# A change to a kernel

A Trainium2 kernel in Tile for eight cores. Each change is traced through the code before it is run; then its result is given, and at the end why.

## The inputs

From the reference program:

~~~python
kernel_name = 'mk_prb_d1_jaxref_r8_28bbe6'
~~~

The reference program's inputs, by name, type and shape, before any split over the cores:

~~~text
L0_attn_x: bfloat16 [4, 512, 256]
L0_attn_wq: bfloat16 [256, 256]
L0_attn_wk: bfloat16 [256, 256]
L0_attn_wv: bfloat16 [256, 256]
L0_attn_wo: bfloat16 [256, 256]
L0_ffn_gate_w: bfloat16 [64, 256]
L0_ffn_w_gate: bfloat16 [64, 256, 176]
L0_ffn_w_up: bfloat16 [64, 256, 176]
L0_ffn_w_down: bfloat16 [64, 176, 256]
L0_ffn_sw_gate: bfloat16 [256, 352]
L0_ffn_sw_up: bfloat16 [256, 352]
L0_ffn_sw_down: bfloat16 [352, 256]
~~~

## The kernel

This version passes the check below. Parts that the changes do not touch are left out, as marked.

~~~python
from contextlib import ExitStack
import numpy as np
import ml_dtypes
from concourse import mybir, bass
from concourse.libnrt import PhysicalAddress, get_dma_mask_from_physical, logical_to_physical_core_id
DT = mybir.dt
BF = DT.bfloat16
F32 = DT.float32
OP = mybir.AluOpType
ACT = mybir.ActivationFunctionType
GROUPS = [list(range(8))]
def input_shard_spec():
# ... lines 13 to 22 left out
def _consts():
# ... lines 24 to 29 left out
    dup = ((p[:, None] // 32 == p[None, :] // 32) & (p[:, None] % 16 == p[None, :] % 16)).astype(np.float32)
# ... lines 31 to 33 left out
    ca = np.concatenate([idperm.reshape(128, 256), dup, hsum, hsel], axis=1)
# ... lines 35 to 40 left out
    L = np.zeros((128, 4, 4, 32), np.float32)
    M = np.zeros((128, 2, 32, 4), np.float32)
# ... lines 43 to 51 left out
    cl = np.concatenate([L.reshape(128, 512).astype(bf), M.reshape(128, 256).astype(bf), mi], axis=1)
    return ca.astype(bf), kt.astype(bf), cl
class Plan:
# ... lines 55 to 59 left out
    def add(self, name, eng, dur, fn, deps=(), alloc=None, free=(), after=0.0):
        engs = eng if isinstance(eng, dict) else {eng: dur}
        t = dict(name=name, engs=engs, fn=fn, deps=list(deps), alloc=alloc, free=list(free), after=after)
# ... lines 63 to 65 left out
    def emit(self, order, engines):
        left = set(self.names)
        for item in order:
# ... lines 69 to 72 left out
            name, _, eng = name.partition("@")
            t = self.names[name]
            left.remove(name)
            if len(t["engs"]) > 1:
                t["fn"](engines[eng])
            else:
# ... lines 79 to 98 stand in the diff
    V, S, G, T, P_ = nc.vector, nc.scalar, nc.gpsimd, nc.tensor, nc.sync
    ca_np, kt_np, cl_np = _consts()
    ca_d = nc.inline_tensor(ca_np, name="cac")
    kt_d = nc.inline_tensor(kt_np, name="ktc")
    cl_d = nc.inline_tensor(cl_np, name="clc")
    x = ins["L0_attn_x"][0]
    out = outs[0].rearrange("b s d -> (b s) d")
    with ExitStack() as es:
# ... lines 107 to 127 left out
        cc = es.enter_context(tc.collective(
            replica_groups=GROUPS, sems=10,
            shared_outs=[sel_rx[:], w_rx[:], key_rx[:], xn_all[:], y_rx[0][:], y_rx[1][:],
                         f_rx[0][:], f_rx[1][:], O_rx[:]]))
        sems = list(cc.sems)
        es.enter_context(tc.manual_schedule())
        def allgather(dst, src, sem):
            inc = cc.remote_dma_broadcast_einops(dst, src, remote_sem=sem, repeat="R p f -> S p R f")
# ... lines 136 to 138 left out
        def alltoall(dst, src, sem):
            inc = cc.remote_dma_broadcast_einops(dst[:], src[:], remote_sem=sem, rearrange="R P S F -> S P R F")
# ... lines 141 to 148 left out
        cl = sb([128, 770], BF, "clt")
# ... lines 150 to 157 left out
        dup = ca[:, 256:384]
        hsum = ca[:, 384:416]
        hsel = ca[:, 416:432]
        Lc = cl[:, 0:512].rearrange("p (u s) -> p u s", u=4)
        emask = cl[:, 512:768]
        mi = cl[:, 768:770].bitcast(F32)
# ... lines 164 to 172 left out
        G.memset(ones[:, 0:128], 1.0)
        G.memset(warm[:], 0.0)
        hs = P_.partition_id() % 2
        hv = V.partition_id() % 2
        xv = x.rearrange("(h B p) f -> h p B f", h=2, B=2)
        S.dma_start(out=gw[:], in_=ins["L0_ffn_gate_w"][:, :])
        S.dma_start(out=wraw["wk"][:], in_=ins["L0_attn_wk"][:, :])
        P_.dma_start(out=xo[:], in_=xv[bass.ds(hs, 1)].rearrange("o p B f -> (o p) B f"))
        S.activation(warm[:, 1:2], warm[:, 0:1], ACT.Exp)
        S.dma_start(out=ca[:], in_=ca_d[:, :])
        sh_ = S.partition_id() % 2
        P_.dma_start(out=xp[:], in_=xv[bass.ds(1 - hs, 1)].rearrange("o p B f -> (o p) B f"))
# ... lines 185 to 194 left out
        G.affine_select(out=ident, in_=ones_, pattern=[[1, 128]], compare_op=OP.is_equal, fill=0.0,
                        base=0, channel_multiplier=-1)
        mhalf = sb([128, 4], F32, "mhalf")
        G.memset(mhalf[:], -0.5)
        tri_t = sb([128, 128], BF, "tri")
        G.affine_select(out=tri_t[:], in_=ones_, pattern=[[1, 128]], compare_op=OP.is_ge, fill=0.0,
                        base=-1, channel_multiplier=-1)
        sx = sb([128, 8, 16], BF, "sx")
        G.memset(sx[:], -0.25)
        scan_a = sb([128, 8, 16], BF, "scan_a")
        G.memset(scan_a[:], 1.0)
        G.memset(scan_a[:, :, 0:1], 0.0)
        vaug = sb([128, 4, 8, 17], BF, "vaug")
        G.memset(vaug[:, :, :, 16:17], 1.0)
        iot = sb([128, 32, 4], BF, "iot")
        G.iota(iot[:], pattern=[[1, 32], [0, 4]], base=-32, channel_multiplier=0, allow_small_or_imprecise_dtypes=True)
# ... lines 211 to 214 left out
        tl = {}
        def task(name, eng, dur, deps=(), alloc=None, free=(), after=0.0):
            def deco(fn):
                plan.add(name, eng, dur, fn, deps, alloc, free, after)
                return fn
            return deco
        def evac(eng, dst, src):
            (eng.tensor_copy if eng is V else eng.copy)(dst, src)
        def any2(a, d):
            return {"ACT": a, "DVE": d}
# ... lines 225 to 231 left out
        def _():
            tl["gwT"] = pm([128, 2, 64], BF)
            for kk in range(2):
                T.transpose(tl["gwT"][:, kk, :], gw[:, kk::2], ident_t[0:64, 0:64])
        @task("gwT_e", "DVE", .13, ["gwT_t"], free=["gwT"])
        def _():
            V.tensor_copy(gwT[:], tl["gwT"][:])
        @task("sgw", "PE", .11, ["gwT_e"], ("mm", "sgw"))
        def _():
            tl["sgw"] = pm([128, 64])
            for kk in range(2):
                T.matmul(tl["sgw"][:], ones_, gwT[:, kk, :], start=kk == 0, stop=kk == 1)
        @task("cn0", "ACT", .10, ["sgw"])
        def _():
            S.activation(cn[:, 0, :], tl["sgw"][:], ACT.Copy, scale=-1.0 / 256)
        @task("cn1", "DVE", .14, ["cn0"], free=["sgw"])
        def _():
            V.scalar_tensor_tensor(cn[:, 1, :], tl["sgw"][:], -1.0 / 256, cn[:, 0, :], op0=OP.mult, op1=OP.subtract)
# ... lines 250 to 254 left out
            def _(b=b):
                V.bn_stats(out=st["xo"][0][:, b, :], in_=xo[:, b, :])
            @task(f"st_xp{b}", "ACT", .9, ["xp"])
            def _(b=b):
                S.activation(junk[:], xp[:, b, :], ACT.Copy, accum_out=sxp[:, b, 0:1])
                S.activation(junk[:], xp[:, b, :], ACT.Square, scale=1.0 / 16, accum_out=sxp[:, b, 1:2])
        @task("ag_xo", "DVE", .35, ["st_xo0", "st_xo1"])
        def _():
            for b in range(2):
                V.bn_aggr(out=st["xo"][1][:, b, :], in_=st["xo"][0][:, b, :])
            V.tensor_scalar(st["xo"][2][:], st["xo"][1][:, :, 1], 1e-5, None, op0=OP.add)
        @task("ag_xp", "DVE", .54, ["st_xp0", "st_xp1"])
        def _():
            mean, msq = st["xp"][1][:, :, 0], st["xp"][1][:, :, 1]
            V.tensor_scalar(mean, sxp[:, :, 0], 1.0 / 256, None, op0=OP.mult)
            V.tensor_tensor(msq, mean, mean, op=OP.mult)
            V.scalar_tensor_tensor(st["xp"][2][:], sxp[:, :, 1], 1e-5, msq, op0=OP.add, op1=OP.subtract)
        for n in ("xo", "xp"):
            @task(f"pow_{n}", "POOL", .66, [f"ag_{n}"])
            def _(n=n):
                G.tensor_tensor(st[n][3][:], st[n][2][:], mhalf[:, 0:2], op=OP.pow)
            @task(f"nb_{n}", "DVE", .07, [f"pow_{n}"])
            def _(n=n):
                V.scalar_tensor_tensor(st[n][4][:], st[n][1][:, :, 0], -1.0, st[n][3][:], op0=OP.mult, op1=OP.mult)
        rso, nbo, rsp = st["xo"][3], st["xo"][4], st["xp"][3]
        xoT = sb([128, 2, 256], BF, "xoT")
        for kk in range(2):
            @task(f"xoT_t{kk}", "PE", .22, ["xo"], ("s", f"xoT{kk}"))
            def _(kk=kk):
                tl["xoT", kk] = pm([128, 256], BF)
                for b in range(2):
                    T.transpose(tl["xoT", kk][:, b * 128:(b + 1) * 128], xo[:, b, kk::2], ident)
            @task(f"xoT_e{kk}", any2(.26, .2), 0, [f"xoT_t{kk}"], free=[f"xoT{kk}"])
            def _(eng, kk=kk):
                evac(eng, xoT[:, kk, :], tl["xoT", kk][:])
        @task("logit", "PE", .64, ["xoT_e0", "xoT_e1", "cn1"], ("mm", "pl"))
# ... lines 291 to 301 left out
        nmx = sb([128, 2], F32, "nmx")
# ... lines 303 to 305 left out
        @task("ge", "DVE", .66, ["logit"])
# ... lines 307 to 313 left out
        @task("sel_x", "POOL", .06, ["ge"])
        def _():
            alltoall(sel_rx, sel_tx, sems[0])
        arrive("sel", "sel_x", .09)
        for b in range(2):
            @task(f"xno{b}", any2(.49, .26), 0, ["nb_xo", "logit"])
            def _(eng, b=b):
                if eng is V:
                    V.tensor_scalar(xn_own[:, b, :], xo[:, b, :], rso[:, b:b + 1], nbo[:, b:b + 1], op0=OP.mult, op1=OP.add)
                else:
                    S.activation(xn_own[:, b, :], xo[:, b, :], ACT.Identity, bias=nbo[:, b:b + 1], scale=rso[:, b:b + 1])
        @task("xn_x", "POOL", .06, ["xno0", "xno1", "sel_x"])
        def _():
            allgather(xn_all[:], xn_own[:].rearrange("p b f -> p (b f)"), sems[1])
        arrive("xn", "xn_x", 2.92)
# ... lines 329 to 332 left out
        @task("nmx", "DVE", .07, ["ge", "pow_xo"])
        def _():
            V.scalar_tensor_tensor(nmx[:], m8[:, :, 0], -1.0, rso[:], op0=OP.mult, op1=OP.mult)
        for b in range(2):
            @task(f"ex{b}", "ACT", .385, ["nmx", "logit"] + (["ex0"] if b else []), free=["pl"] if b else [])
            def _(b=b):
                S.activation(ex[:, b, :], tl["pl"][:, b * 64:(b + 1) * 64], ACT.Exp, bias=nmx[:, b:b + 1],
                             scale=rso[:, b:b + 1], accum_out=sm[:, b:b + 1])
        @task("w_t", "DVE", .55, ["ex0", "ex1"])
        def _():
            V.reciprocal(rsm[:], sm[:])
            for b in range(2):
                tl["w_last"] = V.scalar_tensor_tensor(
                    w_tx[:, :, b * 8:(b + 1) * 8], ex[:, b, :].rearrange("p (c e) -> p c e", e=8),
                    rsm[:, b:b + 1], sel_tx[:, :, b * 8:(b + 1) * 8], op0=OP.mult, op1=OP.mult)
        @task("w_x", "POOL", .06, ["w_t", "key_x"])
        def _():
            alltoall(w_rx, w_tx, sems[2])
            late(load_gu(0, 0, "gate"), tl["w_last"])
            late(load_gu(0, 1, "up"), tl["w_last"])
            late(P_.dma_start(out=cl[:], in_=cl_d[:, :]), tl["w_last"])
            late(load_d(0), tl["w_last"])
            late(load_gu(1, 0, "gate"), tl["w_last"])
# ... lines 356 to 358 left out
        prev = "w_x"
        for nm, d in (("wgu0", 2.18), ("cl", .6), ("wd0", 1.07), ("wgu1", 2.18), ("wd1", 1.07), ("wo", .4)):
            if prev == "w_x":
                plan.add("ld", "EVT", 1.5, lambda: None, ["w_x"])
                prev = "ld"
# ... lines 364 to 366 left out
        arrive("w", "w_x", .09)
        wT, wc = {}, {}
        for n in ("wk", "wq", "wv"):
            @task(f"{n}_mean", "ACT", .4, [n])
            def _(n=n):
                wc[n] = sb([128, 256], BF, n + "_c"), sb([128, 1], F32, n + "_mn")
                S.activation(junk[:], wraw[n][:], ACT.Copy, scale=-1.0 / 256, accum_out=wc[n][1][:])
            @task(f"{n}_c", any2(.4, .33), 0, [f"{n}_mean"])
            def _(eng, n=n):
                if eng is V:
                    V.tensor_scalar(wc[n][0][:], wraw[n][:], wc[n][1][:], None, op0=OP.add)
                else:
                    S.activation(wc[n][0][:], wraw[n][:], ACT.Identity, bias=wc[n][1][:])
        for n in ("wk", "wq"):
            @task(f"{n}_t", "PE", .43, [f"{n}_c", "ca"], ("mm", n))
            def _(n=n):
                tl[n] = pm([128, 2, 8, 2, 16], BF)
                for kk in range(2):
                    for ver in range(2):
                        T.transpose(tl[n][:, kk, :, ver, :], wc[n][0][:, kk::2], idperm[:, ver * 128:ver * 128 + 128])
            @task(f"{n}_e", any2(.48, .33), 0, [f"{n}_t"], free=[n])
            def _(eng, n=n):
                wT[n] = sb([128, 2, 256], BF, n + "T")
                evac(eng, wT[n][:].rearrange("p k c -> p (k c)"), tl[n][:].rearrange("p k h v d -> p (k h v d)"))
        wvT = sb([128, 2, 128], BF, "wvT")
        @task("wv_t", "PE", .2, ["wv_c"], ("mm", "wv"))
        def _():
            tl["wv"] = pm([128, 2, 128], BF)
            for kk in range(2):
                T.transpose(tl["wv"][:, kk, :], wc["wv"][0][:, kk::2], ident)
        @task("wv_e", any2(.26, .2), 0, ["wv_t"], free=["wv"])
        def _(eng):
            evac(eng, wvT[:], tl["wv"][:])
        kT = sb([128, 2, 512], BF, "kT")
        q12 = sb([128, 2, 512], BF, "q12")
        qd = [sb([128, 512], BF, f"qd{i}") for i in range(2)]
        rot = {"wk": kT, "wq": q12}
        raw = {}
        hcol = [[h_ * 256, (1 - h_) * 256] for h_ in (sh_, hv)]
        col = hcol[1]
        slv = [[[bass.ds(a_ * 2 + jb, 1) for jb in range(2)] for a_ in (h_, 1 - h_)] for h_ in (sh_, hv)]
        xnoT = sb([128, 2, 256], BF, "xnoT")
        xpT = sb([128, 2, 256], BF, "xpT")
        xT = [xoT, xpT]
        for nm, src, dst, dep in (("xpT", xp, xpT, ["xp"]), ("xnT", xn_own, xnoT, ["xno0", "xno1"])):
            @task(nm + "_t", "PE", .3, dep, ("mm", nm))
            def _(nm=nm, src=src):
                tl[nm] = pm([128, 2, 256], BF)
                for kk in range(2):
                    for b in range(2):
                        T.transpose(tl[nm][:, kk, b * 128:(b + 1) * 128], src[:, b, kk::2], ident)
            @task(nm + "_e", any2(.48, .33), 0, [nm + "_t"], free=[nm])
            def _(eng, nm=nm, dst=dst):
                evac(eng, dst[:], tl[nm][:])
        rsb = {n: sb([128, 2, 2], BF, n + "_rsb") for n in ("xo", "xp")}
        ktr = [sb([128, 256], BF, f"ktr{w_}") for w_ in range(2)]
        for w_, n in enumerate(("xo", "xp")):
            @task(f"rsb{w_}", "DVE", .2, [f"pow_{n}"])
            def _(n=n):
                V.tensor_copy(rsb[n][:, :, 0], st[n][3][:])
                V.tensor_tensor(rsb[n][:, :, 1], st[n][3][:], rsb[n][:, :, 0], op=OP.subtract)
# ... lines 428 to 434 left out
            @task(f"ktr{w_}", "DVE", .36, [f"rsr{w_}", "kt"], free=[f"rsr{w_}"])
            def _(w_=w_):
                V.tensor_tensor(ktr[w_][:], tl["rsr", w_][:].rearrange("p a b -> p (a b)"), kt[:, bass.ds(col[w_], 256)],
                                op=OP.mult)
        for w_ in range(2):
            for n in ("wk", "wq"):
                @task(f"{n}_p{w_}", "PE", .55, (["xpT_e"] if w_ else ["xoT_e0", "xoT_e1"]) + [f"{n}_e"],
                      ("mm", f"ps{w_}{n}"))
                def _(w_=w_, n=n):
                    tl["ps", n, w_] = pm([128, 2, 256])
                    for qp in range(2):
                        for kk in range(2):
                            T.matmul(tl["ps", n, w_][:, qp, :], wT[n][:, kk, qp * 128:(qp + 1) * 128],
                                     xT[w_][:, kk, :], start=kk == 0 and qp == 0, stop=kk == 1, skip_group_check=True)
                if not w_:
                    @task(f"{n}_v0", any2(.48, .6), 0, [f"{n}_p0"], free=["ps0" + n])
                    def _(eng, n=n):
                        raw[n] = sb([128, 2, 256], BF, n + "raw")
                        evac(eng, raw[n][:], tl["ps", n, 0][:])
                @task(f"{n}_r{w_}", "DVE", .62 if w_ else .335, [f"{n}_p1" if w_ else f"{n}_v0", f"ktr{w_}"],
                      free=["ps1" + n] if w_ else [])
                def _(w_=w_, n=n):
                    V.tensor_tensor(rot[n][:, :, bass.ds(col[w_], 256)], tl["ps", n, 1][:] if w_ else raw[n][:],
                                    ktr[w_][:].unsqueeze(1).broadcast_to([128, 2, 256]), op=OP.mult)
            @task(f"wv_p{w_}", "PE", .3, (["xpT_e"] if w_ else ["xoT_e0", "xoT_e1"]) + ["wv_e"] + (["wv_p0"] if w_ else []), None if w_ else ("mm", "pv"))
# ... lines 460 to 466 left out
            for jb in range(2):
                @task(f"wv_v{w_}{jb}", any2(.25, .2), 0,
                      [f"wv_p{w_}", "pow_xp" if w_ else "pow_xo"] + ([f"wv_v{w_ if jb else 0}{1 - jb}"] if w_ or jb else []),
                      free=["pv"] if w_ and jb else [])
                def _(eng, w_=w_, jb=jb):
                    dst = vaug[:, slv[eng is V][w_][jb], :, 0:16].rearrange("p o h d -> p (o h) d")
                    src = tl["pv"][:, 2 * w_ + jb, :].rearrange("p (h d) -> p h d", d=16)
                    rs = (rsp if w_ else rso)[:, jb:jb + 1]
                    if eng is V:
                        V.tensor_scalar(dst, src, rs, None, op0=OP.mult)
                    else:
                        S.activation(dst, src, ACT.Copy, scale=rs)
        sq = {n: sb([128, 2, 2, 256], BF, n + "_sq") for n in ("wk", "wq")}
        mxn = sb([128, 1], BF, "mxn")
        mx2 = sb([8, 2], F32, "mx2")
        thr = sb([128, 1], F32, "thr")
        G.memset(thr[:], (2 * 4 * 68.0) ** 2)
        bad = sb([128, 1], BF, "bad")
        gate = sb([128, 1], F32, "gate")
        flag_i = sb([1, 1], DT.int32, "flag_i")
        for i, n in enumerate(("wk", "wq")):
            for w_ in range(2):
                @task(f"{n}_q{w_}", any2(.52, .36), 0, [f"{n}_r0", f"{n}_r1"])
                def _(eng, n=n, w_=w_):
                    src = rot[n][:, :, bass.ds(hcol[eng is V][w_], 256)]
                    if eng is V:
                        V.tensor_tensor(sq[n][:, w_], src, src, op=OP.mult)
                    else:
                        S.activation(sq[n][:, w_], src, ACT.Square)
        for w_ in range(2):
            @task(f"nrm{w_}", "PE", .3, [f"wk_q{w_}", f"wq_q{w_}", "ca"] + (["nrm0"] if w_ else []),
                  None if w_ else ("mm", "nrm"))
            def _(w_=w_):
                if not w_:
                    tl["nrm"] = pm([128, 512])
                for i, n in enumerate(("wk", "wq")):
                    for qp in range(2):
                        g = 64 * i + 32 * qp
                        T.matmul(tl["nrm"][g:g + 32, 256 * w_:256 * w_ + 256], hsum, sq[n][:, w_, qp, :],
                                 start=w_ == 0, stop=True, tile_position=(0, g), skip_group_check=True)
        @task("nmx_", "DVE", .6, ["nrm1"], free=["nrm"])
        def _():
            V.tensor_reduce(mxn[:], tl["nrm"][:], axis=mybir.AxisListType.X, op=OP.max)
        @task("nal", "PE", .05, ["nmx_"], ("mm", "nal"))
        def _():
            tl["nal"] = pm([8, 2])
            for i in range(2):
                T.matmul(tl["nal"][:, i:i + 1], hsel[:, 8 * i:8 * i + 8], mxn[:], start=i == 0, stop=True,
                         skip_group_check=True)
        @task("nmax", "DVE", .16, ["nal"], free=["nal"])
        def _():
            V.tensor_copy(mx2[:], tl["nal"][:])
            V.scalar_tensor_tensor(bad[0:8], mx2[:, 1:2], mx2[:, 0:1], thr[0:8], op0=OP.mult, op1=OP.is_gt)
        @task("cnt", "PE", .1, ["nmax"], ("mm", "cnt"))
        def _():
            tl["cnt"] = pm([128, 1])
            T.matmul(tl["cnt"][:], ones[0:8, 0:128], bad[0:8], start=True, stop=True)
        @task("gate", "DVE", .13, ["cnt"], free=["cnt"])
        def _():
            V.tensor_scalar(gate[:], tl["cnt"][:], 0.5, None, op0=OP.is_lt)
            V.tensor_scalar(flag_i[:], tl["cnt"][0:1, :], 0.5, None, op0=OP.is_gt)
        @task("flag", "ALL", .35, ["gate"])
        def _():
            tl["flag"] = nc.values_load(flag_i[0:1, 0:1], engines=(mybir.EngineType.PE, mybir.EngineType.Activation,
                                                                  mybir.EngineType.DVE, mybir.EngineType.Pool, mybir.EngineType.SP),
                                        min_val=0, max_val=1, skip_runtime_bounds_check_because="is_gt gives 0 or 1")
        slow_q, slow_k = sb([32, 8, 512], BF, "slow_q"), sb([32, 8, 512], BF, "slow_k")
        def slow_attention():
            bank = pm([128, 512])
            sp, pt, po = bank[:], ov[:, 0:256].bitcast(BF), ov[:, 256:273]
            for qp in range(2):
                T.matmul(sp, dup, q12[:, qp, :], start=True, stop=True)
                for h4 in range(4):
                    rr = slice(32 * h4, 32 * h4 + 32)
                    S.copy(slow_q[:, 4 * qp + h4, :], sp[rr, :])
                    V.tensor_copy(slow_k[:, 4 * qp + h4, :], kT[rr, qp, :])
            with tc.For_i(0, 8, 1) as h:
                qh, kh = W.tile([32, 512], BF, name="slow_qh"), W.tile([32, 512], BF, name="slow_kh")
                vh, oh = W.tile([128, 4, 17], BF, name="slow_vh"), W.tile([128, 4, 16], BF, name="slow_oh")
                V.tensor_copy(qh[:], slow_q[:, bass.ds(h, 1), :].rearrange("p a t -> p (a t)"))
                V.tensor_copy(kh[:], slow_k[:, bass.ds(h, 1), :].rearrange("p a t -> p (a t)"))
                V.tensor_copy(vh[:], vaug[:, :, bass.ds(h, 1), :].rearrange("p b a d -> p b (a d)"))
                for qb in range(4):
# ... lines 550 to 555 left out
                    S.activation(sc[:, 0:n], sp[:, 0:n], ACT.Copy, scale=0.25)
                    G.affine_select(out=sc[:, n - 128:n], in_=sc[:, n - 128:n], pattern=[[-1, 128]],
                                    compare_op=OP.is_ge, fill=-3e38, base=0, channel_multiplier=1)
                    V.tensor_reduce(mx[:, 0:1], sc[:, 0:n], axis=mybir.AxisListType.X, op=OP.max)
                    V.tensor_scalar(mx[:, 1:2], mx[:, 0:1], -1.0, None, op0=OP.mult)
                    S.activation(p[:, 0:n], sc[:, 0:n], ACT.Exp, bias=mx[:, 1:2])
# ... lines 562 to 564 left out
                    for kb in range(qb + 1):
                        T.matmul(po, pT[:, kb], vh[:, kb, :], start=kb == 0, stop=kb == qb)
                    V.reciprocal(mx[:, 0:1], po[:, 16:17])
                    V.tensor_scalar(oh[:, qb, :], po[:, 0:16], mx[:, 0:1], None, op0=OP.mult)
                V.tensor_copy(O[:, :, bass.ds(h * 16, 16)], oh[:])
        for qp in range(2):
            @task(f"dup{qp}", "PE", .3, ["wq_r0", "wq_r1"], ("mm", f"dup{qp}"))
            def _(qp=qp):
                tl["dup", qp] = pm([128, 512])
                T.matmul(tl["dup", qp][:], dup, q12[:, qp, :], start=True, stop=True)
            @task(f"qd{qp}", any2(.58, .6), 0, [f"dup{qp}", "gate"], free=[f"dup{qp}"])
            def _(eng, qp=qp):
                if eng is V:
                    V.tensor_scalar(qd[qp][:], tl["dup", qp][:], gate[:], None, op0=OP.mult)
                else:
                    S.activation(qd[qp][:], tl["dup", qp][:], ACT.Copy, scale=gate[:])
        cum = sb([128, 8, 16], BF, "cum")
        @task("scan", "DVE", .57, ["sel"])
        def _():
            V.tensor_copy(sx[:, :, 1:16], sel_rx[:].rearrange("p r (B e) -> p e (r B)", B=2)[:, :, 0:15])
            V.tensor_tensor_scan(cum[:].rearrange("p e k -> p (e k)"), scan_a[:].rearrange("p a b -> p (a b)"),
                                 sx[:].rearrange("p e k -> p (e k)"), 0.0, op0=OP.mult, op1=OP.add)
        @task("pos", "PE", .2, ["scan"], ("mm", "pp"))
        def _():
            tl["pp"] = pm([128, 16, 8])
            T.matmul(tl["pp"][:], tri_t[:], sel_rx[:].rearrange("p r f -> p (r f)"), start=True, stop=False)
            T.matmul(tl["pp"][:], ones_, cum[:].rearrange("p e k -> p k e"), start=False, stop=True)
        @task("key", "DVE", .2, ["pos"], free=["pp"])
        def _():
            tl["key"] = V.scalar_tensor_tensor(key_tx[:].rearrange("p r f -> p (r f)"),
                                               tl["pp"][:].rearrange("p k e -> p (k e)"), 0.0,
                                               sel_rx[:].rearrange("p r f -> p (r f)"), op0=OP.min, op1=OP.mult)
        @task("key_x", "POOL", .06, ["key", "xn_x"])
        def _():
            alltoall(key_rx, key_tx, sems[3])
        arrive("keyr", "key_x", .09)
        Dm = [sb([128, 16, 32, 4], BF, f"D{j}") for j in range(2)]
        key_v = key_tx[:].rearrange("p r (B e) -> p (r B) e", B=2)
        xg = [sb([128, 2, 32, 4], BF, f"xg{j}") for j in range(2)]
        wsl = sb([128, 2], F32, "wsl")
# ... lines 605 to 614 stand in the diff
                      None if c else ("mm", f"xg{j}"))
                def _(j=j, c=c):
                    if c == 0:
                        tl["xg", j] = pm([128, 2, 128])
                    for blk in range(8 * c, 8 * c + 8):
                        for kk in range(2):
                            T.matmul(tl["xg", j][:, kk, :],
                                     xn_all[:, blk // 2, (blk % 2) * 256 + kk:(blk % 2) * 256 + 256:2],
                                     Dm[j][:, blk].rearrange("p a e -> p (a e)"),
                                     start=(blk == 0 and kk == 0), stop=(blk == 15), skip_group_check=True)
            @task(f"xg{j}", any2(.27, .33), 0, [f"g{j}1"], free=[f"xg{j}"])
            def _(eng, j=j):
                evac(eng, xg[j][:].rearrange("p k a e -> p (k a e)"), tl["xg", j][:].rearrange("p k s -> p (k s)"))
# ... lines 628 to 635 left out
            def _(j=j):
                ths[j] = W.tile([128, 176], BF, name="eth")
                S.activation(ths[j][:], tl["gu", j][:, 0], ACT.Tanh, scale=0.5)
            @task(f"ag{j}", "DVE", .25, [f"th{j}"])
            def _(j=j):
                ags[j] = W.tile([128, 176], BF, name="eag")
                V.scalar_tensor_tensor(ags[j][:], ths[j][:], 1.0, tl["gu", j][:, 0], op0=OP.add, op1=OP.mult)
            @task(f"hg{j}", "DVE", .25, [f"ag{j}"], free=[f"gu{j}"])
            def _(j=j):
                hgs[j] = W.tile([128, 176], BF, name="ehg")
                V.scalar_tensor_tensor(hgs[j][:], ags[j][:], 0.5, tl["gu", j][:, 1], op0=OP.mult, op1=OP.mult)
            @task(f"ht{j}", "PE", .12, [f"hg{j}"], ("mm", f"ht{j}"))
            def _(j=j):
                tl["ht", j] = pm([88, 2, 128], BF)
                for q in range(2):
                    T.transpose(tl["ht", j][:, q, :], hgs[j][:, q::2], ident)
            @task(f"hte{j}", any2(.26, .2), 0, [f"ht{j}"], free=[f"ht{j}"])
            def _(eng, j=j):
                hT[j] = W.tile([88, 2, 128], BF, name="eht")
                evac(eng, hT[j][:], tl["ht", j][:])
            @task(f"sa{j}", "PE", .35, ["w", "cl", f"D{j}0", f"D{j}1"], ("mm", f"sa{j}"))
            def _(j=j):
                pw = tl["sa", j] = pm([128, 128])
                for q in range(4):
                    for g in range(4):
                        T.matmul(pw[32 * g:32 * g + 32, :], w_rx[:, 2 * q:2 * q + 2, :].rearrange("p r f -> p (r f)"),
                                 Dm[j][:, 4 * q + g].rearrange("p a e -> p (a e)"), start=q == 0, stop=q == 3,
                                 tile_position=(0, 32 * g))
            @task(f"wm{j}", "DVE", .2, [f"sa{j}"], free=[f"sa{j}"])
            def _(j=j):
                wm[j] = W.tile([128, 32, 4], BF, name="wm")
                V.tensor_tensor(wm[j][:].rearrange("p a e -> p (a e)"), tl["sa", j][:], emask[:, 128 * j:128 * j + 128],
                                op=OP.mult)
            @task(f"sb{j}", "PE", .1, [f"wm{j}"], ("mm", f"sb{j}"))
            def _(j=j):
                tl["sb", j] = pm([128, 1])
                for e4 in range(4):
                    T.matmul(tl["sb", j][32 * e4:32 * e4 + 32, :], wm[j][:, :, e4], ones[:, 0:1], start=True, stop=True,
                             tile_position=(0, 32 * e4))
            @task(f"ws{j}", "DVE", .07, [f"sb{j}"], free=[f"sb{j}"])
            def _(j=j):
                V.tensor_copy(wsl[:, j:j + 1], tl["sb", j][:])
# ... lines 678 to 684 left out
            @task(f"y{j}", any2(.36, .39), 0, [f"yp{j}", f"ws{j}"], free=[f"yp{j}"])
            def _(eng, j=j):
                if eng is V:
                    V.tensor_scalar(y_tx[j][:], tl["yp", j][:], wsl[:, j:j + 1], None, op0=OP.mult)
                else:
                    S.activation(y_tx[j][:], tl["yp", j][:], ACT.Copy, scale=wsl[:, j:j + 1])
            @task(f"y_x{j}", "POOL", .06, [f"y{j}"] + (["y_x0"] if j else ["w_x"]))
            def _(j=j):
                allgather(y_rx[j][:], y_tx[j][:], sems[4 + j])
            arrive(f"yr{j}", f"y_x{j}", 1.46)
        sets = [(qp, gp, js) for qp in range(2) for gp in range(2) for js in ((0,), (1,), (2, 3))]
# ... lines 696 to 709 left out
        for i, (qp, gp, js) in enumerate(sets):
            r, width = offs(js)
            @task(f"S{i}", "PE", .3, ["wk_r0", "wk_r1", f"qd{qp}"], ("s", f"S{i}"))
            def _(i=i, qp=qp, gp=gp, r=r):
                sp = tl["S", i] = pm([128, 2, 512])
                for j, o, n in r:
                    for gi in range(2):
                        h4 = 2 * gp + gi
                        rr = slice(32 * h4, 32 * h4 + 32)
                        T.matmul(sp[:, gi, o:o + n], kT[rr, qp, j * 128:(j + 1) * 128], qd[qp][rr, j * 128:512],
                                 start=o == 0, stop=True, tile_position=(32 * h4, 0), skip_group_check=True)
            @task(f"E{i}", "ACT", .9 if width == 512 else .69, [f"S{i}"] + ([f"E{i - 1}"] if i else []), free=[f"S{i}"])
            def _(i=i, width=width):
                tl["P", i] = W.tile([128, 2, 512], BF, name="P", bufs=12)
                S.activation(tl["P", i][:, :, 0:width], tl["S", i][:, :, 0:width], ACT.Exp, scale=0.25)
            @task(f"M{i}", "POOL", .35 * len(js), [f"E{i}"])
            def _(i=i, r=r):
                for j, o, n in r:
                    G.affine_select(out=tl["P", i][:, :, o:o + 128], in_=tl["P", i][:, :, o:o + 128],
                                    pattern=[[0, 2], [1, 128]], compare_op=OP.is_ge, fill=0.0, base=0,
                                    channel_multiplier=-1)
            @task(f"V{i}", "PE", .25, [f"M{i}", "wv_v00", "wv_v01", "wv_v10", "wv_v11"] +
                  ([f"V{i - 1}"] if i % 6 else ["on0"] if i else []))
            def _(i=i, qp=qp, gp=gp, r=r):
                first = i % 6 == 0
                for j, o, n in r:
                    for gi in range(2):
                        for qb in range(j, 4):
                            T.matmul(o4[:, qb, 2 * gp + gi, :],
                                     tl["P", i][:, gi, o + (qb - j) * 128:o + (qb - j) * 128 + 128],
                                     vaug[:, j, qp * 4 + 2 * gp + gi, :], start=first, stop=True, skip_group_check=True)
                            first = False
        for qp in range(2):
            @task(f"on{qp}", "DVE", .63, [f"V{6 * qp + 5}"])
            def _(qp=qp):
                rec = W.tile([128, 4, 4], F32, name="rec")
                V.reciprocal(rec[:], o4[:, :, :, 16])
                V.tensor_tensor(O[:, :, 64 * qp:64 * qp + 64].rearrange("p b (h d) -> p b h d", d=16), o4[:, :, :, 0:16],
                                rec[:].unsqueeze(3).broadcast_to([128, 4, 4, 16]), op=OP.mult)
        @task("slow", "ALL", .45, ["on0", "on1", "flag"], ("mm", "slowA"), free=["slowA"])
        def _():
            with tc.If(tl["flag"] == 1, preferred_fallthrough_block=False):
                slow_attention()
        @task("oo", "DVE", .15, ["slow"])
        def _():
            V.tensor_copy(Oo[:], O[:, bass.ds(2 * hv, 2), :])
        @task("o_x", "POOL", .3, ["slow"])
# ... lines 757 to 768 left out
        arrive("or", "o_x", .15, .4)
        sh = sb([128, 3, 256], BF, "sh")
        sths, sags = {}, {}
        for q in range(3):
            m = 128 if q < 2 else 96
            @task(f"sg{q}", "PE", .55, ["xnT_e", "swgu"], ("mm", f"sg{q}"))
# ... lines 775 to 781 left out
            def _(q=q, m=m):
                sths[q] = W.tile([128, 256], BF, name="sth", bufs=3)
                S.activation(sths[q][0:m], tl["sg", q][:, 0], ACT.Tanh, scale=0.5)
            @task(f"sag{q}", "DVE", .335, [f"sth{q}"])
            def _(q=q, m=m):
                sags[q] = W.tile([128, 256], BF, name="sag", bufs=3)
                V.scalar_tensor_tensor(sags[q][0:m], sths[q][0:m], 1.0, tl["sg", q][:, 0], op0=OP.add, op1=OP.mult)
            @task(f"shh{q}", "DVE", .335, [f"sag{q}"], free=[f"sg{q}"])
            def _(q=q, m=m):
                V.scalar_tensor_tensor(sh[0:m, q, :], sags[q][0:m], 0.5, tl["sg", q][:, 1], op0=OP.mult, op1=OP.mult)
# ... lines 792 to 805 stand in the diff
            for b in range(2):
                T.transpose(tl["feT"][:, b, :], fe[:, b].rearrange("p c j f e -> p (c j f e)"), ident)
        @task("feT_e", any2(.26, .2), 0, ["feT_t"], free=["feT"])
        def _(eng):
            evac(eng, feT[:], tl["feT"][:].rearrange("p a b -> p (a b)"))
        for c in range(4):
            @task(f"c{c}", "PE", .37, ["feT_e", "cl"], ("s", f"c{c}"))
# ... lines 813 to 820 left out
            for i in range(2):
                @task(f"ce{c}{i}", any2(.58, .66), 0, [f"c{c}"] + ([f"ce{c}0"] if i else []), free=[f"c{c}"] if i else [])
                def _(eng, c=c, i=i):
                    t2, u2 = c // 2, c % 2
                    dst = comb[2 * (2 * t2 + i) + u2]
                    if eng is V:
                        V.tensor_scalar(dst[:], tl["c", c][:, i], mi, 0.0, op0=OP.add, op1=OP.max)
                    else:
                        S.activation(dst[:], tl["c", c][:, i], ACT.Relu, bias=mi)
        def pf_mm(b, lhsT, rhs, first=False):
            T.matmul(tl["pf", b][:], lhsT, rhs, start=first, stop=True, skip_group_check=True)
        for b in range(2):
            @task(f"shd{b}", "PE", .4, ["shh0", "shh1", "shh2", "swd"], ("mm", f"pf{b}"))
            def _(b=b):
                tl["pf", b] = pm([128, 256])
                for q in range(3):
                    m = 128 if q < 2 else 96
                    pf_mm(b, sh[0:m, q, b * 128:(b + 1) * 128], swd[0:m, q, :], first=q == 0)
        woT = sb([128, 2, 256], BF, "woT")
        @task("wo_t", "PE", .22, ["wo"], ("mm", "wo"))
        def _():
            tl["wo"] = pm([128, 2, 256], BF)
            for ob in range(2):
                for fh in range(2):
                    T.transpose(tl["wo"][:, fh, ob * 128:(ob + 1) * 128], wo_raw[:, ob, fh * 128:(fh + 1) * 128], ident)
        @task("wo_e", "DVE", .4, ["wo_t"], free=["wo"])
        def _():
            V.tensor_copy(woT[:, 0:1, :], tl["wo"][:, bass.ds(hv, 1), :])
            V.tensor_copy(woT[:, 1:2, :], tl["wo"][:, bass.ds(1 - hv, 1), :])
        OT = sb([128, 2, 2, 128], BF, "OT")
        for w_, (src, dep) in enumerate(((Oo, ["oo"]), (O_rx, ["or"]))):
            @task(f"ot{w_}", "PE", .12, dep, ("mm", f"ot{w_}"))
            def _(w_=w_, src=src):
                tl["ot", w_] = pm([128, 2, 128], BF)
                for b in range(2):
                    T.transpose(tl["ot", w_][:, b, :], src[:, b, :], ident)
            @task(f"ote{w_}", any2(.26, .2), 0, [f"ot{w_}"], free=[f"ot{w_}"])
            def _(eng, w_=w_):
                evac(eng, OT[:, w_], tl["ot", w_][:])
            for b in range(2):
                @task(f"om{w_}{b}", "PE", .14, [f"ote{w_}", "wo_e", f"shd{b}"])
                def _(w_=w_, b=b):
                    pf_mm(b, OT[:, w_, b, :], woT[:, w_, :])
# ... lines 864 to 866 left out
                def _(j=j, b=b):
                    for ec in range(8):
                        pf_mm(b, comb[ec][:, j, b * 128:(b + 1) * 128], y_rx[j][:, ec, :])
        outv = out.rearrange("(r B p) f -> B p r f", r=8, B=2)
        for b in range(2):
            @task(f"f{b}", "DVE", .335, [f"cb0{b}", f"cb1{b}", f"om0{b}", f"om1{b}"], free=[f"pf{b}"])
            def _(b=b):
                V.tensor_tensor(f_tx[b][:], tl["pf", b][:], xo[:, b, :], op=OP.add)
            @task(f"f_x{b}", "POOL", .06, [f"f{b}"] + (["f_x0"] if b else []))
# ... lines 876 to 889 left out
        plan.emit(ORDER, {"ACT": S, "DVE": V, "POOL": G})
~~~

## The check

Each version is built for the chip and then run in the instruction-level simulator with its race detector on. The run must end, and the outputs must be finite and agree with the reference within bounds. A version can fail by a data race, a semaphore race, a deadlock, NaN or inf, wrong values, a read of memory that it has not written, or a refusal by the build. The simulator fills memory that was never written with NaN and refuses most reads of bytes that still belong to an earlier tile. Tile gives a tile its slot at its first write; tiles of one tag take their slots in the order in which the code first writes them, while other ready work may be reordered; a deadlock over slots is found when the kernel is built. The race detector takes semaphore waits and drains, with what follows from them, as order. Queue order serves between TensorE's matmuls and transposes, except in the row-tile case below; on another engine it does not order a compute instruction's write after an earlier compute instruction's read, whatever the distance. It also counts as data races, when nothing orders them, two engines on one PSUM bank and 32-partition quadrant, reads included; two matmuls from different row tiles of one tiling mode into one bank and quadrant; and two Pool instructions in which different Q7 cores both read or both write the same 16 partitions, the cores being counted from each operand's start partition. A wait on an engine's compute instruction covers its earlier compute instructions. Most reads of SBUF or PSUM bytes last written under another tensor's name are refused, padding included.

## Change 1, to the kernel above

~~~diff
--- before.py
+++ after.py
@@ -79,20 +79,20 @@
                 t["fn"]()
         assert not left, left
 ORDER = """
-~8 gwT_t#c wk_mean wk_c@ACT gwT_e st_xo0 st_xo1 ag_xo ~8 xoT_t0#a sgw#c xoT_e0@ACT xoT_t1#b cn0 cn1 wk_t#d xoT_e1@DVE
-wk_e@DVE xpT_t#e st_xp1 xpT_e@DVE pow_xo nb_xo ~2 logit#c rsb0 wq_mean wq_c@DVE st_xp0 ~4 wk_p1#d wv_mean ~2 wq_t#e
-rsr0#a ge sel_x wq_e@ACT ag_xp wk_p0#b wk_v0@ACT xno1@DVE ~5 wq_p0#e sel_l pow_xp nmx xno0@DVE ktr0 rsb1 wk_r0
-wv_c@ACT wq_p1#b ~3 rsr1#a xn_x wq_v0@ACT wv_t#e wv_e@ACT wq_r0 ktr1 ex0 xn_l ~8 wv_p0#e xnT_t#a wq_r1 sel_d wv_p1
-wv_v00@ACT sel wk_r1 wk_q0@DVE wq_q0@ACT wk_q1@DVE wq_q1@ACT dup0#b ~9 nrm0#d scan xnT_e@ACT ~1 nrm1 ex1 nmx_ xn_d
-sg2#a pos#c ~3 nal#d key wv_v01@ACT nb_xp wv_v10@ACT key_x nmax keyr_l ~6 cnt#c wv_v11@ACT sth2 xn gate dup1#d keyr_d
-keyr qd0@ACT D00 w_t w_x w_l sag2 sg0#e flag sth0 S0#b shh2 D01 g00#c E0 S1#a w_d ld qd1@DVE E1 S2#b E2 fe ld_wgu0 D10
-sag0 ld_cl g01 S3#a M0 V0 w S4#b shh0 E3 xg0@DVE ld_wd0 g10#d S5#a cl E4 E5 wgu0 M1 M2 S6#b D11 feT_t#c E6 feT_e@DVE
-gu0#e S7#a g11 S8#b th0 sa0#c E7 E8 xg1@ACT ag0 c0#a wm0 hg0 V1 V2 S9#b ht0#c sb0#d M3 M4 ce00@ACT V3 V4 ld_wgu1 M5
-hte0@ACT M7 ce01@DVE E9 wgu1 V5 gu1#c th1 ws0 S10#a wd0 M8 E10 yp0#d M6 on0 ag1 hg1 sa1#e V6 ld_wd1 V7 y0@ACT wm1
-S11#a E11 M9 c3#b sg1#c ld_wo y_x0 V8 ce30@DVE sb1#d M10 c1#a wd1 ws1 sth1 yr0_l ht1#e ce31@DVE yr0_d yr0 hte1@DVE
-ce10@ACT M11 sag1 ce11@ACT V9 V10 V11 c2#b yp1#d shh1 ~2 shd1#c on1 ce20@ACT y1@ACT ce21@DVE wo y_x1 wo_t#e yr1_l
-shd0#a slow#d oo yr1_d cb01 ot0#d cb00 o_x ote0@ACT yr1 wo_e om01 or_l or_d or ot1#d om00 cb10 ote1@DVE om10 cb11 om11
-f0 f_x0 f1 f_x1
+~8 gwT_t#c gwT_e ~3 sgw#c st_xo0 wk_mean wk_c@ACT st_xo1 cn0 cn1 st_xp1 ag_xo ~2 xoT_t0#a st_xp0 xoT_e0@DVE ~2 wk_t#d
+xoT_t1#b wk_e@DVE xoT_e1@DVE pow_xo rsb0 xpT_t#c xpT_e@DVE nb_xo ~8 logit#d wq_mean wk_p0#e ag_xp wq_c@ACT wk_v0@ACT
+pow_xp wk_p1#c ge sel_x wv_mean rsr0#a ktr0 ~1 wq_t#b rsb1 wq_e@ACT wv_c@ACT ~14 rsr1#e xno0@DVE xno1@ACT nb_xp
+wq_p0#a wk_r0 wq_v0@ACT ktr1 wk_r1 sel_l sel_d wq_p1#b wq_r1 wq_r0 nmx wv_t#e sel xn_x xn_l wv_e@ACT wq_q0@DVE ~2
+xnT_t#a ~1 wv_p0#c wv_p1 wk_q0@ACT wv_v00@DVE wq_q1@DVE scan ~6 nrm0#e wk_q1@ACT ~4 nrm1 nmx_ ~4 pos#b ~6 nal#e key
+ex0 xn_d key_x keyr_l ~1 dup0#b nmax keyr_d cnt#e gate D00@POOL ex1 qd0@DVE keyr dup1#d wv_v01@ACT wv_v10@DVE D01@POOL
+xnT_e@ACT flag ~4 S0#a E0 w_t S1#b E1 xn wv_v11@DVE w_x M0 D10@DVE fe@POOL g00#e D11@DVE S2#a g01 w_l ld w_d qd1@DVE
+S3#b feT_t#c E2 M2 S4#a E3 E4 ld_wgu0 xg0@DVE V0 sg1#d M1 feT_e@DVE S5#b E5 wgu0 g10#c w M3 S6#a S7#b sth1 ld_cl g11
+E6 E7 sag1 cl xg1@ACT S8#a sa1#e shh1 sa0#d E8 S9#b wm1 E9 sb1#c ld_wd0 M4 wm0 M7 gu0#e ld_wgu1 wgu1 ld_wd1 V1 sb0#d
+M6 ld_wo ws1 wd0 S10#a M5 th0 V2 ag0 hg0 gu1#c M9 S11#b E10 th1 ag1 c1#a sg2#e V3 M10 E11 V4 ws0 c2#b hg1 M11 ce10@DVE
+V5 sth2 ce11@ACT ce20@ACT sag2 ht0#c hte0@DVE sg0#d sth0 on0 c0#a ce00@ACT ce21@DVE shh2 yp0#c V6 y0@ACT V7 M8 V8
+ce01@ACT c3#b sag0 ht1#c hte1@ACT V9 wd1 y_x0 V10 yr0_l V11 shh0 shd1#d wo ce30@ACT yp1#c ce31@ACT y1@ACT y_x1 yr0_d
+shd0#e on1 wo_t#a slow#b yr0 cb01 yr1_l oo ot0#c ote0@DVE o_x wo_e yr1_d cb00 om01 or_l or_d or ot1#c om00 yr1 cb10
+ote1@DVE om10 om11 cb11 f0 f1 f_x0 f_x1
 """.split()
 def kernel(tc, ins, outs):
     nc = tc.nc
@@ -605,10 +605,10 @@
         hT, hgs, ths, ags, wm = {}, {}, {}, {}, {}
         for j in range(2):
             for c in range(2):
-                @task(f"D{j}{c}", "DVE", .6, ["key"])
-                def _(j=j, c=c):
+                @task(f"D{j}{c}", {"DVE": .6, "POOL": 9.2 - 8 * (j == 0)}, 0, ["key"])
+                def _(eng, j=j, c=c):
                     sl = slice(c * 8, (c + 1) * 8)
-                    V.tensor_tensor(Dm[j][:, sl],
+                    eng.tensor_tensor(Dm[j][:, sl],
                                     key_v[:, sl, 4 * j:4 * j + 4].unsqueeze(2).broadcast_to([128, 8, 32, 4]),
                                     iot[:].unsqueeze(1).broadcast_to([128, 8, 32, 4]), op=OP.is_equal)
                 @task(f"g{j}{c}", "PE", .98, ["xn", f"D{j}{c}"] + ([f"g{j}0"] if c else []),
@@ -792,14 +792,14 @@
         comb = [sb([128, 2, 256], BF, f"comb{c}") for c in range(8)]
         feT = sb([128, 256], BF, "feT")
         fe = sb([128, 2, 8, 2, 2, 4], BF, "fe")
-        @task("fe", "DVE", .4, ["keyr"])
-        def _():
-            for b in range(2):
-                V.tensor_scalar(fe[:, b, :, :, 1, :],
+        @task("fe", {"DVE": 5, "POOL": .7}, 0, ["keyr"])
+        def _(eng):
+            for b in range(2):
+                eng.tensor_scalar(fe[:, b, :, :, 1, :],
                                 key_rx[:, :, b * 8:(b + 1) * 8].rearrange("p c (j e) -> p c j e", j=2), 16.0, None,
                                 op0=OP.add)
             for b in range(2):
-                V.tensor_tensor(fe[:, b, :, :, 0, :], fe[:, b, :, :, 1, :], fe[:, b, :, :, 1, :], op=OP.mult)
+                eng.tensor_tensor(fe[:, b, :, :, 0, :], fe[:, b, :, :, 1, :], fe[:, b, :, :, 1, :], op=OP.mult)
         @task("feT_t", "PE", .12, ["fe"], ("mm", "feT"))
         def _():
             tl["feT"] = pm([128, 2, 128], BF)
~~~

### Trace

1. Hunk by hunk.
 - `ORDER` is replaced: issue order, engine choices, PSUM slot letters `a` to `e`, and the places of the `_l`/`_d` and wait items all change.
 - `D{j}{c}` becomes a two-engine task. `eng.tensor_tensor` writes `Dm[j][:, sl]` from `key_v` and `iot`. The order names `D00@POOL`, `D01@POOL`, `D10@DVE`, `D11@DVE`.
 - `fe` becomes a two-engine task, run as `fe@POOL`. It reads `key_rx` and writes `fe`.

2. Calling form. `emit` runs `t["fn"](engines[eng])` where `len(t["engs"]) > 1`. Both new dicts have two keys, and both functions take `eng`; D binds `j` and `c` as defaults. `"POOL": G` is in the dict passed to `plan.emit`. `assert not left` needs every task in the order. The families are complete: M 0,2,1,3,4,7,6,5,9,10,11,8; V, E and S 0 to 11; ce 10,11,20,00,21,01,30,31; `cb`, `om`, `sg`, `sth`, `sag`, `shh`, and the loads through `ld_wo`. No printed name is missing.

3. Are the operands legal on Pool? All are SBUF: `Dm`, `iot`, `key_tx`, `key_rx`, `fe`. PSUM, which GpSimd cannot reach, is not touched. D has [128, 8, 32, 4] bf16 with zero-step broadcasts, three free dims. `fe[:, b, :, :, 1, :]` is [128, 8, 2, 4], also three. The kernel already issues `G.tensor_tensor`, with `pow`; the Trainium skill's GPSIMD page lists elementwise adds as slow but runnable there. It does not list `is_equal` by name. The keys are small integers and the arithmetic is the same, so the values stay equal.

4. Does Pool read its own output across cores? `fe`'s `tensor_tensor` reads plane 1, which the `tensor_scalar` just wrote. Both start at partition 0, so core k reads the partitions it wrote. The skill's GPSIMD page warns only about partitions written by a different core; on top of that, tracked tiles get a semaphore. D00 and D01 write disjoint `sl` halves, also from partition 0. The shared-core race rule is not met.

5. Can Pool read `key_rx` before it arrives? The order gives `key_x keyr_l ~1 dup0#b nmax keyr_d ... keyr ... fe@POOL`. The body of `arrive` is left out, so which engine waits is not printed. `sel` serves DVE (`scan`) and PE (`pos`), both reading `sel_rx` after one `arrive`, so the arrival is not tied to one reading engine. On the printed lines no unordered read shows, but this stays a residue.

6. PSUM slots, early part.
 - c: `gwT_t`, freed by `gwT_e`; `sgw`, freed by `cn1`; `xpT_t`, freed by `xpT_e`; `wk_p1`, freed by `wk_r1`; then `wv_p0` until `wv_v11`.
 - d: `wk_t`, freed by `wk_e`; `logit` until `ex1`; `dup1` after that, until `qd1`.
 - e: `wk_p0`, `wk_v0`; `rsr1`, `ktr1`; `wv_t`, `wv_e`; `nrm0`, `nmx_`; `nal`, `nmax`; `cnt`, `gate`.
 - a: `xoT_t0`, `xoT_e0`; `rsr0`, `ktr0`; `wq_p0`, `wq_v0`; `xnT_t` until `xnT_e`, ahead of `S0#a`.
 - b: `xoT_t1`, `xoT_e1`; `wq_t`, `wq_e`; `wq_p1`, `wq_r1`; `pos`, `key`; `dup0`, `qd0`; `S1`.
 Every reuse follows its free.

7. PSUM slots, middle and end.
 - a: S0, S2, S4, S6, S8, S10, each after the matching E; `c1` after `E10`; `c0` after `ce11`; `wo_t` after `ce01`.
 - b: S1, S3, S5, S7, S9, S11; `c2` after `E11`; `c3` after `ce21`; `slow` after `ce31`.
 - c: `feT_t` after `wv_v11`; `g10` after `feT_e`; `sb1` after `xg1`; `gu1` after `ws1`; `ht0` after `hg1`; `yp0` after `hte0`; `ht1` after `y0`; `yp1` after `hte1`; `ot0` after `y1`; `ot1` after `ote0`.
 - d: `sg1` after `qd1`; `sa0` after `shh1`; `sb0` after `wm0`; `sg0` after `ws0`; `shd1` after `shh0`.
 - e: `g00` after `gate`; `sa1` after `xg0`; `gu0` after `wm1`; `sg2` after `hg0`; `shd0` after `shh2`.
 The two-bank users S and c stay on a and b. No cycle is found here.

8. Accumulation groups. `wv_p0 wv_p1` stay adjacent. `V6` follows `on0`, which reads `o4`. `cb01` and `om01` follow `shd1`; `cb00` and `om00` follow `shd0`. `g00` precedes `g01`, and `g10` precedes `g11`. Each of these groups issues its `start` first.

9. Are the data dependencies kept? `wk_r0` follows `wk_v0` and `ktr0`; `wq_r0` follows `wq_v0`. `ag_xp` follows both `st_xp`. `V2` follows `M2`, `V5` follows `M5`, `V8` follows `M8`. `sa1` follows `w`, `cl`, `D10`, `D11`. `yp0` follows `wd0`, `hte0`; `y0` follows `ws0`. `w_t` sets `tl["w_last"]` before `w_x`. All hold.

10. `W` tags, where the two-expert order changes. The passing order had `hg0 ... ht0#c ... hg1`. The new one has `hg0 gu1#c ... hg1 ... ht0#c`, so both `ehg` tiles are live at once: `hgs[1]` is first written before the transpose that reads `hgs[0]` is emitted. One slot would make `hg1` wait for a release after `ht0`, while `ht0#c` needs the bank that `gu1#c` holds until `hg1`: a deadlock. The creation of `W` is left out. What prints: `sth` and `sag`, with three instances, carry `bufs=3`, and `P`, with twelve, carries `bufs=12`, while tags with two instances give none. That fits a default of two, which holds both tiles. The verdict cannot rest on the unseen figure.

11. Other `W` tags. `th0 ag0 hg0` all precede `th1 ag1`. `sb1` precedes `wm0`. `yp0` precedes `hte1`. `sth`/`sag` have three slots for three uses even in the order 1, 2, 0. `P` never reuses a slot within its twelve.

12. Exchanges. Every core issues `sel_x`, `xn_x`, `key_x`, `w_x`, `y_x0`, `y_x1`, `o_x` in that order, and no arrival is awaited before its own send: `sel` after `sel_x`, `xn` after `xn_x`, `yr0` after `y_x0`. Every core runs the same list, so no cross-core cycle forms. `D00` and `D01` on Pool wait only on `key`; `fe` stands after `w_x`, so its wait cannot hold that send back.

13. PSUM readers on two engines. `wv_v00@DVE`, `wv_v01@ACT`, `wv_v10@DVE`, `wv_v11@DVE` share one bank; the task dependencies chain 00, 01, 10, 11. `ce10`/`ce11` and the other pairs chain through `ce{c}0`. For the `wv_v` reads, order is kept by tracked accesses in the bank.

14. Weighing. Nothing certain fails on the printed lines. The possible faults, first met first, are Pool's read of `key_rx` with an unseen arrival, and the second live `ehg` slot. The riskiest new access is `eng.tensor_scalar` on `key_rx` from Pool; `["keyr"]` with `keyr` ahead of `fe@POOL` in the order closes it as far as the page shows. The forecast is a pass.

Verdict before the run: it passes the check (chance of passing: 80 in 100).

### Result

The version was refused by the build.

~~~text
AssertionError: tensor_tensor on nc.gpsimd: is_equal with in0 dt.bfloat16, in1 dt.bfloat16 and out dt.bfloat16 has no Pool-engine datapath: with a floating-point out the Pool engine runs only pow, or add, subtract and mult on floating-point inputs (neuron-cc: NCC_IBIR766 "the Pool engine only supports pow/add/subtract/mult for float TensorTensor", or NCC_IXCG966 / NCC_IXCG083 when in0 is a 32- or 64-bit integer); use nc.vector.tensor_tensor
~~~

## Trying a fix

The message refuses `tensor_tensor` on `nc.gpsimd`: `is_equal` with two bf16 inputs and a bf16 output. With a floating-point output, Pool runs only pow, or add, subtract and mult on floating-point inputs. `D{j}{c}` has that form: `key_v`, `iot` and `Dm[j]` are bf16 and the operator is `OP.is_equal`. The changed body calls `eng.tensor_tensor`, and the order's `D00@POOL` and `D01@POOL` pass `G` as `eng`. Step 3 left this operator open and judged by value alone. A repair that keeps these two `tensor_tensor` compares has to issue both on an engine that has the operator for them. `D10@DVE` and `D11@DVE` already run the same body on Vector, so the two order tokens suffice. `fe@POOL` uses only add and mult on bf16, which the message allows, and stays.

~~~diff
--- before.py
+++ after.py
@@ -85,5 +85,5 @@
 wq_p0#a wk_r0 wq_v0@ACT ktr1 wk_r1 sel_l sel_d wq_p1#b wq_r1 wq_r0 nmx wv_t#e sel xn_x xn_l wv_e@ACT wq_q0@DVE ~2
 xnT_t#a ~1 wv_p0#c wv_p1 wk_q0@ACT wv_v00@DVE wq_q1@DVE scan ~6 nrm0#e wk_q1@ACT ~4 nrm1 nmx_ ~4 pos#b ~6 nal#e key
-ex0 xn_d key_x keyr_l ~1 dup0#b nmax keyr_d cnt#e gate D00@POOL ex1 qd0@DVE keyr dup1#d wv_v01@ACT wv_v10@DVE D01@POOL
+ex0 xn_d key_x keyr_l ~1 dup0#b nmax keyr_d cnt#e gate D00@DVE ex1 qd0@DVE keyr dup1#d wv_v01@ACT wv_v10@DVE D01@DVE
 xnT_e@ACT flag ~4 S0#a E0 w_t S1#b E1 xn wv_v11@DVE w_x M0 D10@DVE fe@POOL g00#e D11@DVE S2#a g01 w_l ld w_d qd1@DVE
 S3#b feT_t#c E2 M2 S4#a E3 E4 ld_wgu0 xg0@DVE V0 sg1#d M1 feT_e@DVE S5#b E5 wgu0 g10#c w M3 S6#a S7#b sth1 ld_cl g11
~~~

All four compares now go to Vector, as in the passing version, so no Pool `tensor_tensor` with `is_equal` is left. Each needs only `key`, which stands earlier, and both come before `g00` and `g01`, so no cycle arises. No tile and no PSUM slot is added. What the build had not reached may still fail: `fe@POOL` reading `key_rx`, and the two live `ehg` tiles whose slot count is not printed. Both look sound, so a pass is likely. Chance of passing: 86 in 100.

The patched version passed the check.

The run confirms that the patch cures the fault, though the patched version was not run on a chip. `D00` and `D01` lose their place on Pool; `fe@POOL` and the new order stay. The `"POOL"` entry in the `D{j}{c}` dict still offers the refused engine. It cannot be dropped alone: with one key left `emit` calls `t["fn"]()` without an engine, so the body would also have to go back to `V.tensor_tensor` without `eng`. The first try says that the message allows `fe`'s add; the message speaks of `tensor_tensor`, and that add is an `eng.tensor_scalar`.

## Why change 1 failed

The rule comes from the build's message: whether Pool takes a `tensor_tensor` depends on the ALU op together with the dtypes, and no comparison is among the ops it allows for a floating-point output. Before the change the body of `D{j}{c}` named `V.tensor_tensor`, so its comparison was always issued on Vector. The `tensor_tensor` in `fe` uses `OP.mult`, which is allowed.

On a chip. The build refuses this version, so no program exists and nothing reaches a chip.

The trace in hindsight. Step 3 went wrong. It asked whether the operands were legal on Pool, checked memory space and the number of dims, then took "The kernel already issues `G.tensor_tensor`, with `pow`" as cover for another op. It even noted that `is_equal` was not listed by name, and closed on the values staying equal. On the printed lines of the starting kernel, Pool `tensor_tensor` appears only with `OP.pow`. Step 14 carried the error on: it found nothing certain to fail and named the `eng.tensor_scalar` on `key_rx` as the riskiest access, without weighing the comparison moved to Pool.

The two residues did not decide the case. Pool's read of `key_rx` in `fe` and the order `hg0 gu1#c ... hg1 ... ht0#c` both stand in the patched version, which passed. So the arrival covered Pool's read for the check, and the two live `ehg` tiles brought no deadlock over slots. Step 8 has a harmless slip: `wv_p0` and `wv_p1` do not "stay" adjacent, since the starting order had `wv_p0#e xnT_t#a wq_r1 sel_d wv_p1`; the change makes them adjacent.

To carry over. When a `tensor_tensor` moves from the Vector engine to Pool, check its ALU op together with the output dtype: a floating-point output leaves only pow, or add, subtract and mult on floating-point inputs, so a comparison such as `is_equal` is refused. One legal Pool op does not vouch for another.
